# A change to a kernel

A Trainium2 kernel in raw Bass. Each change is traced through the code before it is run; then its result is given, and at the end why.

## The inputs

From the reference program:

~~~python
kernel_name = 'mk_perceiver_d1_seqx_r4_7ed362'
~~~

The reference program's inputs, by name, type and shape:

~~~text
x: float32 [1, 256, 512]
ctx_2048: float32 [1, 4096, 512]
mask_BxSx4224_bf0: bool [1, 256, 1056]
L0_xattn_wq: float32 [512, 512]
L0_xattn_wk: float32 [512, 512]
L0_xattn_wv: float32 [512, 512]
L0_xattn_wo: float32 [512, 512]
L0_attn_Wqa: float32 [512, 192]
L0_attn_g_qa: float32 [192]
L0_attn_Wqb: float32 [192, 3072]
L0_attn_Wkva: float32 [512, 192]
L0_attn_g_kva: float32 [128]
L0_attn_Wkvb: float32 [128, 4096]
L0_attn_Wo: float32 [2048, 512]
L0_ffn_router_w: float32 [512, 32]
L0_ffn_router_bias: float32 [32]
L0_ffn_w_gate: float32 [32, 512, 256]
L0_ffn_w_up: float32 [32, 512, 256]
L0_ffn_w_down: float32 [32, 256, 512]
L0_ffn_sw_gate: float32 [512, 512]
L0_ffn_sw_up: float32 [512, 512]
L0_ffn_sw_down: float32 [512, 512]
~~~

## The kernel

This version passes the check below. Parts that the changes do not touch are left out, as marked.

~~~python
from contextlib import ExitStack
import numpy as np
import concourse.bass as bass
from concourse import mybir
F32 = mybir.dt.float32
F32R = mybir.dt.float32r
ALU = mybir.AluOpType
ACT = mybir.ActivationFunctionType
AX = mybir.AxisListType.X
P = 128
T = 256
D = 512
NC = D // P
CTX = 4096
NG = CTX // 512
KEYS = CTX + T
HEADS, NOPE, ROPE, VDIM = 16, 128, 64, 128
Q_RANK, KV_RANK = 192, 128
QB = Q_RANK - P
PAIRS = HEADS // 2
E, GROUPS, TOP_GROUPS, TOP, I = 32, 8, 4, 8, 256
# ... lines 22 to 26 left out
XSCALE = 1.0 / float(np.sqrt(D))
MSCALE = float(NOPE + ROPE) ** -0.5
MASKED = -1e30
TAKEN = -3e38
T_WQ, T_WK, T_CT, T_WV, T_CN, T_WO, T_QKV, T_M = 0, 1, 2, 10, 11, 19, 20, 21
T_E = T_M + PAIRS
OFF = (0, 1280, 2304)
SLOT = 3072
X_SIZES = (1024, 1024)
Q_SIZES = (768, 768)
M_SIZES = (896, 1024)
# ... lines 38 to 52 stand in the diff
V_H = V_LN3 + 4
class Tile:
    def __init__(self, j, s):
        self.slot = s % 2
        self.loaded = (j + (s // 2 + 1)) * 16
        self.number = j * 2 + s
    def split(self, k):
        return self.number + 1 if k < 2 else self.number + (1 - T_E)
    def free(self, k):
        return self.number - 1 if k < 2 else self.number + (-1 - T_E)
def perceiver_layer(nc, x, small, wq, wk, wv, wo, ctx_t, ctx_n, w_qkv, w_rope, w_mla, w_exp, out):
    with ExitStack() as ctx:
        def sb(name, shape, dt=F32):
            return ctx.enter_context(nc.sbuf_tensor(name, shape, dt))
        def sem(name):
            return ctx.enter_context(nc.semaphore(name))
        bank = [ctx.enter_context(nc.psum_tensor(f"bank{b}", [P, 512], F32)) for b in range(8)]
        raw = sb("raw", [P, 2, SLOT])
        w_hi = sb("w_hi", [P, 2, SLOT], F32R)
        w_lo = sb("w_lo", [P, 2, SLOT], F32R)
        smalls = sb("smalls", [P, C_END])
        first_rows = sb("first_rows", [P, 2 * (D + P)])
        res = first_rows[:, :].rearrange("p (h n) -> p h n", h=2)[:, :, 0:D]
        ident = first_rows[:, D:D + P]
        zero_r = sb("zero_r", [P, P], F32R)
        xn = sb("xn", [P, 2, D])
# ... lines 79 to 104 stand in the diff
        def op(at, *shape):
            v = operands[:, at:at + int(np.prod(shape))]
            names = "abc"[:len(shape)]
            if len(shape) == 1:
                return v
# ... lines 110 to 118 stand in the diff
        kvc_hi, kvc_lo = ckr_hi[:, 0, :], ckr_lo[:, 0, :]
        kr_hi, kr_lo = ckr_hi[:, 1, :], ckr_lo[:, 1, :]
        mqk_hi, mqk_lo = op(4608, 2, 2, T), op(5632, 2, 2, T)
        mq_hi, mq_lo = mqk_hi[:, :, 0, :], mqk_lo[:, :, 0, :]
        mk_hi, mk_lo = mqk_hi[:, :, 1, :], mqk_lo[:, :, 1, :]
        mv_hi, mv_lo = op(7168, 2, 2, T), op(8192, 2, 2, T)
        mpt_hi, mpt_lo = op(9216, 2, 512), op(10240, 2, 512)
# ... lines 126 to 132 stand in the diff
        qkv_row = row(2176, 768).rearrange("p (h n) -> p h n", h=2)
        qc_row = row(640, 512).rearrange("p (h n) -> p h n", h=2)
        kvc_row = row(1408, 256).rearrange("p (h n) -> p h n", h=2)
# ... lines 136 to 158 left out
        used = [sem(f"used{k}") for k in range(3)]
        bank_full = [sem(f"bank_full{b}") for b in range(8)]
        ev_hi = sem("ev_hi")
        ev_lo = sem("ev_lo")
# ... lines 163 to 166 left out
        power_set = sem("power_set")
        var_ready = sem("var_ready")
        rstd_ready = sem("rstd_ready")
# ... lines 170 to 178 stand in the diff
        last_rope = sem("last_rope")
        rows_ready = sem("rows_ready")
        m_bias_ready = sem("m_bias_ready")
# ... lines 182 to 200 left out
        def split_hi(act, t, k, sizes, first=False):
            act.wait_ge((loaded_b if k else loaded_a)[t.slot], t.loaded)
            if not first:
                act.wait_ge(used[k], t.free(k))
            at, n = OFF[k], sizes[k]
            act.copy(w_hi[:, t.slot, at:at + n], raw[:, t.slot, at:at + n]).then_inc(hi_split[k], 1)
        def split_lo(eng, t, k, sizes):
            eng.wait_ge(hi_split[k], t.split(k))
            at, n = OFF[k], sizes[k]
            eng.tensor_tensor(w_lo[:, t.slot, at:at + n], raw[:, t.slot, at:at + n],
                              w_hi[:, t.slot, at:at + n].bitcast(F32), ALU.subtract) \
               .then_inc(lo_split[k], 1)
# ... lines 213 to 226 left out
        def out_hi(act, b, full, hi, n, rows=slice(0, P), at=0, scale=1.0):
            act.wait_ge(bank_full[b], full)
            act.activation(hi, bank[b][rows, at:at + n], ACT.Copy, scale=scale).then_inc(ev_hi, 1)
        def out_lo(dve, b, number, hi, lo, n, rows=slice(0, P), at=0):
            dve.wait_ge(ev_hi, number)
            dve.tensor_tensor(lo, bank[b][rows, at:at + n], hi.bitcast(F32), ALU.subtract) \
               .then_inc(ev_lo, 1)
        def flat(v):
            return v.rearrange("p a b -> p (a b)")
        def half(h):
            return slice(h * P, h * P + P)
        def chunks(v, b, h, rows, at, n):
            return v[rows, at:at + n, half(h)], bank[b][rows, 0:n * P].rearrange("p (c n) -> p c n", c=n)
        def half_hi(act, b, full, hi, h, n, rows=slice(0, P), at=0):
# ... lines 241 to 243 left out
        def half_lo(dve, b, number, hi, lo, h, n, rows=slice(0, P), at=0):
# ... lines 245 to 248 left out
        def tokens_hi(act, b, full, hi, h):
            for k in range(2):
                half_hi(act, b + k, full, hi, h, 2, at=2 * k)
        def tokens_lo(dve, b, number, hi, lo, h):
            for k in range(2):
                half_lo(dve, b + k, number + k, hi, lo, h, 2, at=2 * k)
# ... lines 255 to 266 left out
        def rope_keys(eng, h):
# ... lines 268 to 270 left out
            eng.tensor_tensor(kr_cos[h], raw_k, cos, ALU.mult).then_inc(kr_part, 1)
# ... lines 272 to 276 left out
            both = [P, 2, ROPE]
            eng.tensor_tensor(kr_row[:, h, :].rearrange("p (d n) -> p d n", d=2),
                              kr_cos[h].unsqueeze(1).broadcast_to(both), kr_sin[h].unsqueeze(1).broadcast_to(both),
                              ALU.add).then_inc(kr_done, 1)
        block = ctx.enter_context(nc.Block())
        @block.sync
        def _(sp):
            def load(t, src, sizes, first=False):
                for part, k, at, n in ((loaded_a, 0, 0, sizes[0]), (loaded_b, 1, sizes[0], sum(sizes[1:]))):
                    if not first:
                        sp.wait_ge(lo_split[k], t.free(k))
                    sp.dma_start(raw[:, t.slot, OFF[k]:OFF[k] + n], src[:, at:at + n]).then_inc(part[t.slot], 16)
# ... lines 289 to 296 left out
            sp.dma_start(rope_raw, w_rope[:, :, :]).then_inc(rope_w_loaded, 16)
# ... lines 298 to 314 left out
            for k, (h, at, n) in enumerate(((0, 0, 512), (1, 0, 256), (1, 256, 256))):
                sp.wait_ge(res_done, 4 + 2 * NE - 1 + k)
                sp.dma_start(out[:, h, at:at + n], res[:, h, at:at + n]).then_inc(stored, 16)
            sp.wait_ge(stored, 48)
        @block.tensor
        def _(pe):
            def product(o, a, b, start, stop, told=None):
                ins = pe.matmul(o, a[0], b[0], start=start, stop=False)
                if told is not None:
# ... lines 324 to 331 stand in the diff
                pe.wait_ge(lo_split[k], t.split(k))
            def wcols(t, at, n, rows=P):
                return w_hi[0:rows, t.slot, at:at + n], w_lo[0:rows, t.slot, at:at + n]
            def x_chunk(t, c, at=0, n=512):
                return wcols(t, OFF[c // 2] + (c % 2) * 512 + at, n)
            def transpose_half(src, h, b, ready_sem, count, told=None):
                pe.wait_ge(ready_sem, count)
                for c in range(NC):
                    ins = pe.transpose(bank[b + c // 2][:, (c % 2) * P:(c % 2) * P + P],
                                       src[:, h, c * P:c * P + P], ident)
                    if told is not None and c == 0:
                        ins.then_inc(told, 1)
                    if c % 2:
                        ins.then_inc(bank_full[b + c // 2], 1)
            def project_t(t, first_bank, told=None, split=None):
                for m in range(NC):
                    b = first_bank + m // 2
                    for c in range(NC):
                        if m == 0 and c % 2 == 0:
                            ready(t, c // 2)
                            if split is not None:
                                pe.wait_ge(ev_lo, split + c // 2)
                        ins = product(bank[b][:, (m % 2) * T:(m % 2) * T + T], x_chunk(t, c, m * P, P),
                                      (xt_hi[:, c, :], xt_lo[:, c, :]), c == 0, c == NC - 1,
                                      told if m == c == 0 else None)
                        if m == NC - 1 and c == 1:
# ... lines 358 to 379 stand in the diff
            def project_q():
                for c in range(NC):
                    if c % 2:
                        ready(Tile(0, T_WQ), c // 2)
                    else:
                        pe.wait_ge(wq_lo_split, c // 2 + 1)
                        pe.wait_ge(ev_lo, V_LN1 + 2 + c // 2)
                    for m in range(NC):
# ... lines 388 to 390 left out
                        if c == 1 and m == NC - 1:
                            ins.then_inc(used[0], 1)
# ... lines 393 to 400 left out
            for h in range(2):
                transpose_half(xn, h, 4 * h, xn_ready, h + 1)
                for _ in range(2 + 2 * h):
                    zeros(7, True)
            project_q()
            project_t(Tile(0, T_WK), 4, told=used[1])
# ... lines 407 to 423 stand in the diff
            score_group(0, 1)
# ... lines 425 to 482 stand in the diff
                pe.wait_ge(qc_ready, 2 * (h + 1))
                for c in range(2):
                    ins = pe.transpose(bank[4 + 3 * h][:, c * P:c * P + P], qc_row[:, h, c * P:c * P + P], ident)
                ins.then_inc(bank_full[4 + 3 * h], 1)
            def transpose_kv(h):
                pe.wait_ge(rows_ready, h + 1)
                pe.transpose(bank[5 + h][:, 0:P], kvc_row[:, h, :], ident)
                ins = pe.transpose(bank[5 + h][:, P:2 * P], kr_row[:, h, :], ident)
                ins.then_inc(bank_full[5 + h], 1)
            def qkv_half(h, midway):
                t = Tile(0, T_QKV)
                for c in range(NC):
                    if c % 2 == 0:
                        pe.wait_ge(ev_lo, V_LN2 + 2 * h + c // 2)
# ... lines 497 to 500 left out
                    if h == 1 and c == 1:
                        ins.then_inc(used[0], 1)
# ... lines 503 to 521 left out
            pe.wait_ge(ev_lo, V_C)
# ... lines 523 to 526 left out
            pe.wait_ge(ev_lo, V_C + 1)
# ... lines 528 to 547 left out
            def rope_scores(told=None):
                for h, at, n in ((1, 0, T), (0, T, P)):
                    for a, b in ((qr_hi, kr_hi), (qr_hi, kr_lo), (qr_lo, kr_hi)):
                        for hd in range(2):
                            rows = slice(hd * ROPE, hd * ROPE + ROPE)
                            ins = pe.matmul(bank[2 + hd][:, at:at + n], a[rows, h, :], b[rows, 0:n],
                                            start=h == 1 and a is qr_hi and b is kr_hi, stop=False,
                                            skip_group_check=True)
# ... lines 556 to 590 left out
            def pair_step(j, s, first_out=False):
# ... lines 592 to 613 left out
                normed, rope = j * 8 + 4 * s, j * 2 + (s + 2)
# ... lines 615 to 649 left out
            last = Tile(0, T_M + PAIRS - 1)
            ring = (PAIRS - 1) % 2
            def score_last():
# ... lines 653 to 661 left out
                for d in range(2):
                    for a, b in ((qr_hi, kr_hi), (qr_hi, kr_lo), (qr_lo, kr_hi)):
                        for hd in range(2):
                            h = hd ^ d
                            rows = slice(hd * ROPE, hd * ROPE + ROPE)
# ... lines 667 to 784 left out
            pe.wait_ge(ev_lo, V_H + 1)
# ... lines 786 to 799 left out
            def down_last():
                s = NE - 1
                t = Tile(0, T_E + s)
                pe.wait_ge(ev_lo, V_H + s)
                ready(t, 1)
                for h, b, at, n in ((0, 6, 0, 512), (1, 7, 0, 256), (1, 0, 256, 256)):
                    if b > 5:
                        pe.wait_ge(res_done, 2 * s + h + 1)
# ... lines 808 to 814 left out
        def _(act):
# ... lines 816 to 827 left out
            for b in range(2):
                out_hi(act, 4 + b, F45["k"], flat(k_hi[:, 2 * b:2 * b + 2, :]), 512)
            act.wait_ge(small_loaded, 16)
            act.copy(flat(rw_hi[:, :, :]), smalls[:, C_RW:C_RW + NC * E]).then_inc(consts_rounded, 1)
            act.wait_ge(rope_w_loaded, 16)
            for c in (slice(0, 2), slice(2, 4)):
                act.copy(rope_w[:, 0, c, :], rope_raw[:, c, :]).then_inc(rope_w_hi, 1)
            with act.Fori(0, NG // 2) as j:
# ... lines 836 to 880 stand in the diff
            tokens_hi(act, 4, F45["ln2"], xt_hi, 1)
            def compressed_q_hi(h):
                half_hi(act, 4 + 3 * h, (F67 if h else F45)["c"], qc_hi, h, 2)
            def compressed_kv_hi(h):
                half_hi(act, 5 + h, (F67 if h else F45)["c"], ckr_hi, h, 2)
            def rope_rows(h, g):
                b = h if g else 2 + h
                act.wait_ge(bank_full[b], (F01 if g else F23)["rope"])
                act.copy(q_raw[:, h, g * 512:g * 512 + 512], bank[b][:, :]).then_inc(q_raw_ready, 1)
# ... lines 890 to 902 left out
            def head_exps(j, s, hd):
                for i, (h, at, n) in enumerate(((1, 0, T), (0, T, P))):
# ... lines 905 to 907 left out
                    act.activation(p, p, ACT.Exp, bias=m_bias[:, k:k + 1], scale=-1.0,
                                   accum_out=m_sum[:, k:k + 1]).then_inc(m_exp, 1)
# ... lines 910 to 924 left out
            act.activation(qr_hi, bank[5][:, 0:T].rearrange("p (h n) -> p h n", h=2), ACT.Copy).then_inc(ev_hi, 1)
# ... lines 926 to 944 left out
            def last_exp(h, hd):
# ... lines 946 to 949 left out
                act.activation(p, p, ACT.Exp, bias=m_bias[:, k:k + 1], scale=-1.0,
                               accum_out=m_sum[:, k:k + 1]).then_inc(m_exp, 1)
# ... lines 952 to 1004 left out
        def _(dve):
            step = [0]
            def then(ins):
                step[0] += 1
                ins.then_inc(vec, 1)
                dve.wait_ge(vec, step[0])
# ... lines 1011 to 1017 left out
            def normalize(h, roots):
                dve.wait_ge(rstd_ready, roots)
                dve.tensor_scalar(xn[:, h, :], res[:, h, :], mean_var[:, h, 0:1], rstd[:, h:h + 1],
                                  ALU.subtract, ALU.mult).then_inc(xn_ready, 1)
            def add_to_residual(b, full, h, number):
                dve.wait_ge(bank_full[b + h], full)
                dve.tensor_tensor(res[:, h, :], bank[b + h][:, :], res[:, h, :], ALU.add) \
                   .then_inc(res_done, 1)
                dve.wait_ge(res_done, number)
# ... lines 1027 to 1042 left out
            split_pair_lo(V_Q, 2, q_hi, q_lo)
            for k in range(2):
                split_lo(dve, Tile(0, T_CT), k, X_SIZES)
            split_pair_lo(V_K, 4, k_hi, k_lo)
            dve.wait_ge(consts_rounded, 1)
            dve.tensor_tensor(flat(rw_lo[:, :, :]), smalls[:, C_RW:C_RW + NC * E],
                              flat(rw_hi[:, :, :]).bitcast(F32), ALU.subtract).then_inc(rw_split, 1)
            for k, c in enumerate((slice(0, 2), slice(2, 4))):
# ... lines 1051 to 1097 stand in the diff
                dve.tensor_scalar(xn[:, h, :], res[:, h, :], mean_var[:, h, 0:1], None, ALU.subtract) \
                   .then_inc(xn_ready, 1)
                dve.tensor_scalar(var_eps[:, h:h + 1], mean_var[:, h, 1:2], LN_EPS, None, ALU.add) \
                   .then_inc(var_ready, 1)
            def gained_q(h):
                dve.wait_ge(bank_full[2 + h], F23["qkv"])
                both = [P, 2, QB]
                dve.tensor_tensor(qc_row[:, h, 0:P], bank[2 + h][:, 0:P], smalls[:, C_GQ:C_GQ + P],
                                  ALU.mult).then_inc(qc_ready, 1)
                dve.tensor_tensor(qc_row[:, h, P:2 * P].rearrange("p (d n) -> p d n", d=2),
                                  bank[2 + h][:, P:Q_RANK].unsqueeze(1).broadcast_to(both),
                                  smalls[:, C_GQ + P:C_GQ + Q_RANK].unsqueeze(1).broadcast_to(both),
                                  ALU.mult).then_inc(qc_ready, 1)
# ... lines 1111 to 1122 left out
            def kv_rows(h):
                dve.wait_ge(rstd_ready, 5 + h)
                dve.wait_ge(kr_done, h + 1)
                dve.scalar_tensor_tensor(out=kvc_row[:, h, :], in0=qkv_row[:, h, Q_RANK:Q_RANK + KV_RANK],
                                         scalar=rstd[:, 3 + 2 * h:4 + 2 * h], in1=smalls[:, C_GKV:C_GKV + KV_RANK],
                                         op0=ALU.mult, op1=ALU.mult).then_inc(rows_ready, 1)
            def query_scales():
                roots = rstd[:, 2:6].rearrange("p (h k) -> p h k", k=2)[:, :, 0]
                then(dve.tensor_tensor(q_root[:, :], roots, rstd[:, 0:2], ALU.mult))
                dve.tensor_scalar(q_neg[:, :], q_root[:, :], -MSCALE, None, ALU.mult).then_inc(q_scale_ready, 1)
                dve.wait_ge(q_scale_ready, 1)
            def compressed_q_lo(h):
# ... lines 1135 to 1149 stand in the diff
            gained_q(0)
            scaled_rows(0)
            mean_square(0, 0)
# ... lines 1153 to 1170 left out
            def head_bias(j, s, hd):
                dve.wait_ge(bank_full[2 + hd], j * 4 + (F23["scores"] + 2 * s))
                for h, at, n in ((1, 0, T), (0, T, P)):
                    masked_scores(2 + hd, at, n, pair_probs[:, hd, at:at + n], h, 2 * hd + h)
            def head_normalize(j, s, hd):
                dve.wait_ge(m_exp, j * 8 + (4 * s + 2 * hd + 2))
                k = slice(2 * hd, 2 * hd + 2)
                dve.reciprocal(m_inv[:, k], m_sum[:, k]).then_inc(m_inv_ready, 1)
                dve.wait_ge(m_inv_ready, j * 4 + (2 * s + hd + 1))
                for h, at, n in ((1, 0, T), (0, T, P)):
                    v = pair_probs[:, hd, at:at + n]
                    dve.tensor_scalar(v, v, m_inv[:, 2 * hd + h:2 * hd + h + 1], None, ALU.mult).then_inc(m_norm, 1)
# ... lines 1183 to 1367 left out
            def last_add():
                s = NE - 1
                for h, b, full, at, n in ((0, 6, F6["moe"] + s // 2, 0, 512), (1, 7, F7["moe"] + s // 2, 0, 256),
                                          (1, 0, F01["moe"] + NE // 2, 256, 256)):
                    dve.wait_ge(bank_full[b], full)
                    dve.wait_ge(res_done, 3 + 2 * s + h)
                    dve.scalar_tensor_tensor(out=res[:, h, at:at + n], in0=bank[b][:, 0:n], scalar=weights[:, h, s:s + 1],
                                             in1=res[:, h, at:at + n], op0=ALU.mult, op1=ALU.add).then_inc(res_done, 1)
# ... lines 1376 to 1393 left out
        def _(pool):
# ... lines 1395 to 1398 left out
            pool.memset(zero_r.bitcast(F32)[:, :], 0.0).then_inc(zeroed, 1)
            pool.memset(power[:, :], -0.5).then_inc(power_set, 1)
# ... lines 1401 to 1406 stand in the diff
                root(3 + h, h, 1)
            pool.wait_ge(lo_split[1], Tile(0, T_QKV).split(1))
            split_lo(pool, Tile(0, T_M), 1, M_SIZES)
# ... lines 1410 to 1412 left out
            for pair in range(1, PAIRS):
                if pair == PAIRS // 2:
# ... lines 1415 to 1417 left out
                else:
                    pool.wait_ge(bank_full[3], F23["pt"] + 2 * (pair - 2))
# ... lines 1420 to 1422 left out
def _rope_tables():
    half = np.arange(0, ROPE, 2, dtype=np.float32) / np.float32(ROPE)
# ... lines 1425 to 1431 left out
def kernel(**inputs):
# ... lines 1433 to 1435 left out
    rows = np.zeros((P, 2, D + P), np.float32)
# ... lines 1437 to 1441 left out
    for at, table in ((C_COS, cos), (C_SIN, sin)):
# ... lines 1443 to 1470 left out
        return np.stack(np.split(w, 2, axis=axis))
# ... lines 1472 to 1490 left out
~~~

## The check

Each version is built for the chip and then run in the instruction-level simulator with its race detector on. The run must end, and the outputs must be finite and agree with the reference within bounds. A version can fail by a data race, a semaphore race, a deadlock, NaN or inf, wrong values, a read of memory that it has not written, or a refusal by the build. The simulator fills memory that was never written with NaN and refuses most reads of bytes that still belong to an earlier tile.

## Change 1, to the kernel above

~~~diff
--- before.py
+++ after.py
@@ -38,15 +38,17 @@
 E_SIZES = (1280, 1024, 768)
 C_MASK, C_COS, C_SIN, C_RW, C_BIAS, C_GQ, C_GKV, C_TIE = 0, 256, 512, 768, 896, 960, 1152, 1280
 C_END = C_TIE + 2 * GROUPS * GROUPS
-F01 = dict(ln1=1, s_even=2, s_new=6, pt_even=7, ot=11, ln2=12, rope=13, y=14, ln3=15, h_t=16, moe=16)
-F23 = dict(q=1, s_odd=2, pt_new=6, pt_odd=7, ot=11, qkv=12, rope=13, scores=14, pt=15, ln3=30, moe=30)
+F01 = dict(ln1=1, s_even=2, ln2=8, rope=9, y=10, ln3=11, h_t=12, moe=12)
+F0 = dict(s_new=6, sums=7)
+F1 = dict(tops=6, top_all=7)
+F23 = dict(q=1, s_odd=2, o=6, qkv=7, rope=8, scores=9, pt=10, ln3=25, moe=25)
 F45 = dict(ln1=1, k=2, v=3, wo=4, ln2=5, c=6)
 F4 = dict(qk=7, o_last=15, rows=16, moe=17)
 F5 = dict(rope_t=7, o=8, o_last=15, rows=16, moe=17)
-F67 = dict(pv=1, c=2, rows=11)
+F67 = dict(o=1, c=2, rows=11)
 F6 = dict(v=3, router=12, moe=13)
 F7 = dict(qk=3, score=12, moe=13)
-V_LN1, V_Q, V_K, V_V, V_PT, V_OT, V_LN2, V_C, V_M0 = 1, 5, 7, 9, 11, 29, 33, 37, 41
+V_LN1, V_Q, V_K, V_P0, V_V, V_PN, V_P1, V_OT, V_LN2, V_C, V_M0 = 1, 5, 7, 9, 12, 14, 15, 22, 26, 30, 34
 V_MLA = V_M0 + 4
 PER_PAIR = 6
 V_LN3 = V_MLA + (PAIRS - 1) * PER_PAIR + 4
@@ -79,26 +81,22 @@
         var_eps = sb("var_eps", [P, 6])
         power = sb("power", [P, 6])
         rstd = sb("rstd", [P, 6])
-        neg_max = sb("neg_max", [P, 2])
-        exp_bias = sb("exp_bias", [P, 2])
+        top_row = sb("top_row", [P, 2])
+        row_sum = sb("row_sum", [P, 2])
         weights = sb("weights", [P, 2, NE])
         xt_hi = sb("xt_hi", [P, NC, T], F32R)
         xt_lo = sb("xt_lo", [P, NC, T], F32R)
-        probs = sb("probs", [P, 2, 2, 512])
-        o_row = sb("o_row", [P, 2, D])
+        rope_raw = sb("rope_raw", [P, 4, 512])[:, :, :]
+        tops = sb("tops", [P, 4, T])
         rw_hi = sb("rw_hi", [P, NC, E], F32R)
         rw_lo = sb("rw_lo", [P, NC, E], F32R)
         stat = sb("stat", [P, 2, 6])
         mean_var = sb("mean_var", [P, 2, 2])
-        row_max = sb("row_max", [P, 2, NG + 1])
-        sums = sb("sums", [P, 2, NG + 1])
-        row_sum = sb("row_sum", [P, 2])
         row_inv = sb("row_inv", [P, 2])
         m_bias = sb("m_bias", [P, 4])
         m_sum = sb("m_sum", [P, 4])
         m_inv = sb("m_inv", [P, 4])
         rope_w = sb("rope_w", [P, 2, 4, 512], F32R)
-        rope_raw = probs[:, :, :, :].rearrange("p a b n -> p (a b) n")
         q_neg = sb("q_neg", [P, 2])
         q_root = sb("q_root", [P, 2])
         operands = sb("operands", [P, 11776], F32R)
@@ -110,9 +108,10 @@
             return v.rearrange(f"p ({' '.join(names)}) -> p {' '.join(names)}",
                                **dict(zip(names[1:], shape[1:])))
         q_hi, q_lo = op(0, NC, T), op(1024, NC, T)
-        k_hi, k_lo = op(2048, NC, T), op(3072, NC, T)
-        v_hi, v_lo = op(4096, 2, D), op(5120, 2, D)
-        pt_hi, pt_lo = op(6144, 2, 2, 512), op(8192, 2, 2, 512)
+        k_hi, k_lo = op(2064, NC, T), op(3088, NC, T)
+        v_hi, v_lo = op(4112, 2, D), op(5136, 2, D)
+        pt_hi, pt_lo = op(6272, 2, 4, T), op(8320, 2, 4, T)
+        new_pt_hi, new_pt_lo = op(10368, 2, T), op(10880, 2, T)
         ot_hi, ot_lo = op(0, NC, T), op(1024, NC, T)
         qc_hi, qc_lo = op(2048, 2, T), op(2560, 2, T)
         ckr_hi, ckr_lo = op(3072, 2, T), op(3840, 2, T)
@@ -126,7 +125,13 @@
         qr_hi, qr_lo = mpt_hi[:, :, 384:512], mpt_lo[:, :, 384:512]
         mo_hi, mo_lo = op(6656, 2, T), op(11264, 2, T)
         h_hi, h_lo = op(0, 2, 512), op(1024, 2, 512)
-        scores = sb("scores", [P, 2, KEYS])
+        score_rows = sb("score_rows", [P, 2 * KEYS])
+        scores = score_rows[:, :].rearrange("p (h n) -> p h n", h=2)
+        def by_keys(at, n):
+            return score_rows[:, at:at + n * T].rearrange("p (k t) -> p k t", t=T)
+        new_keys = by_keys(CTX * 2, 2)
+        top_pair, top, top_all = tops[:, 0:2, :], tops[:, 2, :], tops[:, 3, :]
+        total_parts = xn[:, :, :].rearrange("p h (k t) -> p (h k) t", t=T)
         def row(at, n):
             return scores[:, 0, at:at + n]
         squares = row(1664, 320), row(2944, 320)
@@ -170,9 +175,14 @@
         xn_ready = sem("xn_ready")
         s_copied = sem("s_copied")
         s_max = sem("s_max")
-        bias_ready = sem("bias_ready")
+        top_ready = sem("top_ready")
+        top_row_ready = sem("top_row_ready")
+        top_shared = sem("top_shared")
+        lowered = sem("lowered")
+        lowered_late = sem("lowered_late")
         p_ready = sem("p_ready")
-        o_ready = sem("o_ready")
+        summed = sem("summed")
+        totals = sem("totals")
         res_done = sem("res_done")
         kr_part = sem("kr_part")
         kr_done = sem("kr_done")
@@ -324,8 +334,10 @@
                     ins.then_inc(told, 1)
                 pe.matmul(o, a[0], b[1], start=False, stop=False)
                 return pe.matmul(o, a[1], b[0], start=False, stop=stop)
-            def added(o, a, b, start, stop):
-                pe.matmul(o, a[0], b[0], start=start, stop=False, skip_group_check=True)
+            def added(o, a, b, start, stop, told=None):
+                ins = pe.matmul(o, a[0], b[0], start=start, stop=False, skip_group_check=True)
+                if told is not None:
+                    ins.then_inc(told, 1)
                 pe.matmul(o, a[0], b[1], start=False, stop=False, skip_group_check=True)
                 return pe.matmul(o, a[1], b[0], start=False, stop=stop, skip_group_check=True)
             def ready(t, k):
@@ -358,22 +370,6 @@
                             ins.then_inc(used[0], 1)
                     if m % 2:
                         ins.then_inc(bank_full[b], 1)
-            def project_rows(t, a_hi, a_lo, first_bank, width=512, told=None, split=None, midway=(None, None)):
-                for h in range(2):
-                    for c in range(NC):
-                        if split is not None and c % 2 == 0:
-                            pe.wait_ge(ev_lo, split + 2 * h + c // 2)
-                        if h == 0 and c % 2 == 0:
-                            ready(t, c // 2)
-                        w = wcols(t, OFF[c // 2] + (c % 2) * width, width)
-                        ins = product(bank[first_bank + h][:, 0:width],
-                                      (a_hi[:, c, half(h)], a_lo[:, c, half(h)]), w, c == 0, c == NC - 1,
-                                      told if h == c == 0 else None)
-                        if h == 1 and c == 1:
-                            ins.then_inc(used[0], 1)
-                        if c == 1 and midway[h] is not None:
-                            midway[h]()
-                    ins.then_inc(bank_full[first_bank + h], 1)
             def zeros(b, stop):
                 pe.matmul(bank[b][:, :].rearrange("p (a b) -> p a b", a=4), zero_r[:, :],
                           zero_r[:, :].unsqueeze(1).broadcast_to([P, 4, P]), start=True, stop=stop)
@@ -407,17 +403,18 @@
             pe.wait_ge(ev_lo, V_Q + 1)
             def score_group(j, s):
                 t = Tile(j, T_CT + s)
-                for h in range(2):
-                    b = 2 * (s % 2) + h
+                for pair in range(2):
+                    b = 2 * (s % 2) + pair
                     if not isinstance(j, int):
-                        pe.wait_ge(s_copied, j * 4 + (2 * s + h - 3))
+                        pe.wait_ge(s_copied, j * 4 + (2 * s + pair - 3))
                     for c in range(NC):
-                        if h == 0 and c % 2 == 0:
+                        if pair == 0 and c % 2 == 0:
                             ready(t, c // 2)
-                        ins = product(bank[b][:, :], (q_hi[:, c, half(h)], q_lo[:, c, half(h)]),
-                                      x_chunk(t, c), c == 0, c == NC - 1,
-                                      used[1] if h == c == 0 else None)
-                        if h == 1 and c == 1:
+                        for k in range(2):
+                            ins = added(bank[b][:, k * T:k * T + T], x_chunk(t, c, (2 * pair + k) * P, P),
+                                        (q_hi[:, c, :], q_lo[:, c, :]), c == k == 0, c == NC - 1,
+                                        used[1] if pair == c == k == 0 else None)
+                        if pair == 1 and c == 1:
                             ins.then_inc(used[0], 1)
                     ins.then_inc(bank_full[b], 1)
             score_group(0, 0)
@@ -425,58 +422,114 @@
             with pe.Fori(1, NG // 2) as j:
                 score_group(j, 0)
                 score_group(j, 1)
-            for h in range(2):
-                pe.wait_ge(s_copied, 2 * (NG - 2) + h + 1)
-                for c in range(NC):
-                    ins = product(bank[h][:, 0:T], (q_hi[:, c, half(h)], q_lo[:, c, half(h)]),
-                                  (k_hi[:, c, :], k_lo[:, c, :]), c == 0, c == NC - 1,
-                                  used[1] if h == c == 0 else None)
-                ins.then_inc(bank_full[h], 1)
-            project_rows(Tile(0, T_WV), xt_hi, xt_lo, 4)
-            def transpose_probs(ring, exps, blocks=4, told=None):
+            pe.wait_ge(s_copied, 2 * (NG - 2) + 1)
+            for c in range(NC):
+                for k in range(2):
+                    ins = added(bank[0][:, k * T:k * T + T], (k_hi[:, c, half(k)], k_lo[:, c, half(k)]),
+                                (q_hi[:, c, :], q_lo[:, c, :]), c == k == 0, c == NC - 1,
+                                used[1] if c == k == 0 else None)
+            ins.then_inc(bank_full[0], 1)
+            def transpose_tops():
+                pe.wait_ge(top_ready, 1)
                 for h in range(2):
-                    pe.wait_ge(p_ready, exps + (h + 1))
-                    for k in range(blocks):
-                        ins = pe.transpose(bank[2 * ring + h][:, k * P:k * P + P],
-                                           probs[:, ring, h, k * P:k * P + P], ident)
-                        if told is not None and h == k == 0:
-                            ins.then_inc(told, 1)
-                    ins.then_inc(bank_full[2 * ring + h], 1)
-            def times_values(ring, t, number, last=False, midway=None):
+                    ins = pe.transpose(bank[1][:, half(h)], top[:, half(h)], ident)
+                ins.then_inc(bank_full[1], 1)
+            def share_tops():
+                pe.wait_ge(top_row_ready, 1)
                 for h in range(2):
-                    pe.wait_ge(ev_lo, number + h)
+                    ins = pe.transpose(bank[1][:, T + h * P:T + h * P + P],
+                                       top_row[:, h:h + 1].broadcast_to([P, P]), ident)
+                ins.then_inc(bank_full[1], 1)
+            def project_values():
+                t = Tile(0, T_WV)
+                for h in range(2):
+                    for c in range(NC):
+                        if h == 0 and c % 2 == 0:
+                            ready(t, c // 2)
+                        ins = product(bank[4 + h][:, :], (xt_hi[:, c, half(h)], xt_lo[:, c, half(h)]),
+                                      x_chunk(t, c), c == 0, c == NC - 1)
+                        if h == 1 and c == 1:
+                            ins.then_inc(used[0], 1)
+                        if h == 0 and c == 1:
+                            transpose_tops()
+                    ins.then_inc(bank_full[4 + h], 1)
+                    if h == 0:
+                        share_tops()
+            project_values()
+            out_banks = 6, 7, 2, 3
+            def context_chunk(t, k, m):
+                return x_chunk(t, k, m * P, P)
+            def times_first():
+                t = Tile(0, T_CN)
+                for k in range(4):
+                    pe.wait_ge(ev_lo, V_P0 + min(k, 2))
+                    if k % 2 == 0:
+                        ready(t, k // 2)
+                    for m in range(NC):
+                        ins = product(bank[out_banks[m]][:, 0:T], context_chunk(t, k, m),
+                                      (pt_hi[:, 0, k, :], pt_lo[:, 0, k, :]), k == 0, False,
+                                      used[1] if k == m == 0 else None)
+                    if k == 1:
+                        ins.then_inc(used[0], 1)
+                ins.then_inc(used[1], 1)
+            def times_new():
+                pe.wait_ge(ev_lo, V_PN)
+                for k in range(2):
+                    for m in range(NC):
+                        product(bank[out_banks[m]][:, 0:T], (v_hi[:, k, m * P:m * P + P], v_lo[:, k, m * P:m * P + P]),
+                                (new_pt_hi[:, k, :], new_pt_lo[:, k, :]), False, False)
+            def times_context(j, s):
+                t = Tile(j, T_CN + s)
+                pe.wait_ge(ev_lo, j * 2 + (V_P1 + s - 1))
+                for k in range(4):
+                    if k % 2 == 0:
+                        ready(t, k // 2)
+                    for m in range(NC):
+                        ins = product(bank[out_banks[m]][:, 0:T], context_chunk(t, k, m),
+                                      (pt_hi[:, s % 2, k, :], pt_lo[:, s % 2, k, :]), False, False)
+                    if k == 1:
+                        ins.then_inc(used[0], 1)
+                ins.then_inc(used[1], 1)
+            def transpose_totals():
+                pe.wait_ge(totals, 2)
+                for h in range(2):
+                    ins = pe.transpose(bank[0][:, half(h)], total_parts[:, 0, half(h)], ident)
+                ins.then_inc(bank_full[0], 1)
+            def times_last():
+                s = NG - 1
+                t = Tile(0, T_CN + s)
+                pe.wait_ge(ev_lo, V_P1 + s - 1)
+                for m in range(NC):
+                    if m == NC - 1:
+                        transpose_totals()
                     for k in range(4):
-                        if h == 0 and k % 2 == 0:
+                        if m == 0 and k % 2 == 0:
                             ready(t, k // 2)
-                        ins = product(bank[6 + h][:, :], (pt_hi[:, ring, h, k * P:k * P + P],
-                                                          pt_lo[:, ring, h, k * P:k * P + P]),
-                                      x_chunk(t, k), False, last and k == 3)
-                        if h == 1 and k == 1:
+                        ins = product(bank[out_banks[m]][:, 0:T], context_chunk(t, k, m),
+                                      (pt_hi[:, s % 2, k, :], pt_lo[:, s % 2, k, :]), False, k == 3)
+                        if m == NC - 1 and k == 1:
                             ins.then_inc(used[0], 1)
-                            if midway is not None:
-                                midway()
-                    if last:
-                        ins.then_inc(bank_full[6 + h], 1)
-                if not last:
-                    ins.then_inc(used[1], 1)
-            transpose_probs(1, 0, blocks=2, told=used[1])
-            transpose_probs(0, 2)
-            for h in range(2):
-                pe.wait_ge(ev_lo, V_PT + h)
-                for k in range(2):
-                    product(bank[6 + h][:, :], (pt_hi[:, 1, h, k * P:k * P + P], pt_lo[:, 1, h, k * P:k * P + P]),
-                            (v_hi[:, k, :], v_lo[:, k, :]), k == 0, False)
+                    ins.then_inc(bank_full[out_banks[m]], 1)
+            times_first()
+            times_new()
             with pe.Fori(0, NG // 2 - 1) as j:
-                transpose_probs(1, j * 4 + 4)
-                times_values(0, Tile(j, T_CN), j * 4 + (V_PT + 2))
-                transpose_probs(0, j * 4 + 6)
-                times_values(1, Tile(j, T_CN + 1), j * 4 + (V_PT + 4))
-            transpose_probs(1, 2 * NG)
-            times_values(0, Tile(0, T_CN + 6), V_PT + 14)
-            times_values(1, Tile(0, T_CN + 7), V_PT + 16, last=True,
-                         midway=lambda: transpose_half(o_row, 0, 0, o_ready, 1))
-            project_rows(Tile(0, T_WO), ot_hi, ot_lo, 4, told=used[1], split=V_OT,
-                         midway=(lambda: transpose_half(o_row, 1, 2, o_ready, 2), None))
+                times_context(j, 1)
+                times_context(j, 2)
+            times_last()
+            def project_out():
+                t = Tile(0, T_WO)
+                for h in range(2):
+                    for c in range(NC):
+                        if h == 0:
+                            pe.wait_ge(ev_lo, V_OT + c)
+                            if c % 2 == 0:
+                                ready(t, c // 2)
+                        ins = product(bank[4 + h][:, :], (ot_hi[:, c, half(h)], ot_lo[:, c, half(h)]),
+                                      x_chunk(t, c), c == 0, c == NC - 1, used[1] if h == c == 0 else None)
+                        if h == 1 and c == 1:
+                            ins.then_inc(used[0], 1)
+                    ins.then_inc(bank_full[4 + h], 1)
+            project_out()
             def rest(k):
                 return slice(k * QB, k * QB + QB)
             def transpose_q(h):
@@ -836,45 +889,51 @@
                 for s in range(2):
                     for k in range(2):
                         split_hi(act, Tile(j, T_CT + s + 1), k, X_SIZES)
-                    for h in range(2):
-                        b = 2 * s + h
+                    for pair in range(2):
+                        b = 2 * s + pair
                         act.wait_ge(bank_full[b], j + (F01["s_even"] if s == 0 else F23["s_odd"]))
-                        act.copy(scores[:, h, bass.ds(j * 1024 + s * 512, 512)], bank[b][:, :]) \
+                        act.copy(score_rows[:, bass.ds(j * 2048 + (s * 1024 + pair * 512), 512)], bank[b][:, :]) \
                            .then_inc(s_copied, 1)
-            for h in range(2):
-                act.wait_ge(bank_full[h], F01["s_new"])
-                act.copy(scores[:, h, CTX:KEYS], bank[h][:, 0:T]).then_inc(s_copied, 1)
             for k in range(2):
                 split_hi(act, Tile(0, T_CN), k, X_SIZES)
-            def exps(ring, at, n, sum_at):
-                for h in range(2):
-                    act.activation(probs[:, ring, h, 0:n], scores[:, h, at], ACT.Exp, bias=exp_bias[:, h:h + 1],
-                                   scale=XSCALE, accum_out=sums[:, h, sum_at]).then_inc(p_ready, 1)
-            def probs_hi(ring, full, n=512):
-                for h in range(2):
-                    out_hi(act, 2 * ring + h, full, pt_hi[:, ring, h, 0:n], n)
-            act.wait_ge(bias_ready, 1)
-            exps(1, slice(CTX, KEYS), T, slice(NG, NG + 1))
-            exps(0, slice(0, 512), 512, slice(0, 1))
+            act.wait_ge(s_max, 2 * NG + 2)
+            act.copy(flat(new_keys), bank[0][:, :]).then_inc(s_copied, 1)
+            def exps(v):
+                act.activation(v, v, ACT.Exp, scale=XSCALE).then_inc(p_ready, 1)
+            def probs_hi(ps, hi, v):
+                act.wait_ge(p_ready, ps)
+                act.activation(hi, v, ACT.Copy).then_inc(ev_hi, 1)
+            for i, (at, n) in enumerate(((0, 1), (1, 1), (2, 2))):
+                act.wait_ge(lowered, i + 1)
+                v = score_rows[:, at * T:(at + n) * T]
+                exps(v)
+                probs_hi(i + 1, flat(pt_hi[:, 0, at:at + n, :]), v)
             for b in range(2):
                 out_hi(act, 4 + b, F45["v"], v_hi[:, b, :], 512)
-            probs_hi(1, F23["pt_new"], T)
-            exps(1, slice(512, 1024), 512, slice(1, 2))
-            probs_hi(0, F01["pt_even"])
-            with act.Fori(0, NG // 2 - 1) as j:
-                for s in range(2):
-                    exps(s, bass.ds(j * 1024 + (s + 2) * 512, 512), 512, bass.ds(j * 2 + (s + 2), 1))
-                    probs_hi(1 - s, j + (F23["pt_odd"] if s == 0 else F01["pt_even"] + 1))
-                    for k in range(2):
-                        split_hi(act, Tile(j, T_CN + s + 1), k, X_SIZES)
-            probs_hi(1, F23["pt_odd"] + 3)
-            for s in (NG - 1, NG):
-                for k in range(2):
-                    split_hi(act, Tile(0, T_CN + s), k, X_SIZES)
-            tokens_hi(act, 0, F01["ot"], ot_hi, 0)
+            act.wait_ge(lowered, 4)
+            exps(flat(new_keys))
+            probs_hi(4, flat(new_pt_hi[:, :, :]), flat(new_keys))
+            split_hi(act, Tile(0, T_CN + 1), 0, X_SIZES)
+            act.wait_ge(lowered, 5)
+            act.copy(top_all, bank[1][:, T:2 * T]).then_inc(top_shared, 1)
+            exps(score_rows[:, 1024:2048])
+            probs_hi(5, flat(pt_hi[:, 1, :, :]), score_rows[:, 1024:2048])
+            split_hi(act, Tile(0, T_CN + 1), 1, X_SIZES)
+            for g in range(2, NG):
+                t = Tile(0, T_CN + g)
+                v = score_rows[:, g * 1024:g * 1024 + 1024]
+                act.wait_ge(lowered_late, g - 1)
+                exps(v)
+                split_hi(act, t, 0, X_SIZES)
+                act.wait_ge(used[1], t.free(1))
+                probs_hi(g + 4, flat(pt_hi[:, g % 2, :, :]), v)
+                split_hi(act, t, 1, X_SIZES)
+            for k in range(2):
+                split_hi(act, Tile(0, T_WO), k, X_SIZES)
+            for c, (b, full) in enumerate(((6, F67["o"]), (7, F67["o"]), (2, F23["o"]), (3, F23["o"]))):
+                out_hi(act, b, full, ot_hi[:, c, :], T)
             for k in range(2):
                 split_hi(act, Tile(0, T_QKV), k, Q_SIZES)
-            tokens_hi(act, 2, F23["ot"], ot_hi, 1)
             split_hi(act, Tile(0, T_M), 0, M_SIZES)
             tokens_hi(act, 0, F01["ln2"], xt_hi, 0)
             split_hi(act, Tile(0, T_M), 1, M_SIZES)
@@ -1051,47 +1110,77 @@
                 dve.wait_ge(rope_w_hi, k + 1)
                 dve.tensor_tensor(rope_w[:, 1, c, :], rope_raw[:, c, :], rope_w[:, 0, c, :].bitcast(F32),
                                   ALU.subtract).then_inc(rope_w_lo, 1)
+            dve.memset(top_pair, TAKEN).then_inc(s_max, 1)
             with dve.Fori(0, NG // 2) as j:
                 for s in range(2):
                     for k in range(2):
                         split_lo(dve, Tile(j, T_CT + s + 1), k, X_SIZES)
-                    for h in range(2):
-                        dve.wait_ge(s_copied, j * 4 + (2 * s + h + 1))
-                        dve.tensor_reduce(row_max[:, h, bass.ds(j * 2 + s, 1)],
-                                          scores[:, h, bass.ds(j * 1024 + s * 512, 512)], AX, ALU.max) \
+                    for pair in range(2):
+                        n = 2 * s + pair + 1
+                        dve.wait_ge(s_copied, j * 4 + n)
+                        dve.wait_ge(s_max, j * 4 + n)
+                        dve.tensor_tensor(flat(top_pair), flat(top_pair),
+                                          score_rows[:, bass.ds(j * 2048 + (s * 1024 + pair * 512), 512)], ALU.max) \
                            .then_inc(s_max, 1)
-            for h in range(2):
-                dve.wait_ge(s_copied, 2 * NG + h + 1)
-                dve.tensor_reduce(row_max[:, h, NG:NG + 1], scores[:, h, CTX:KEYS], AX, ALU.max) \
-                   .then_inc(s_max, 1)
-            dve.wait_ge(s_max, 2 * NG + 2)
-            then(dve.tensor_reduce(neg_max[:, :], row_max[:, :, :], AX, ALU.max, negate=True))
-            dve.tensor_scalar(exp_bias[:, :], neg_max[:, :], XSCALE, None, ALU.mult).then_inc(bias_ready, 1)
             for k in range(2):
                 split_lo(dve, Tile(0, T_CN), k, X_SIZES)
+            dve.wait_ge(bank_full[0], F0["s_new"])
+            dve.wait_ge(s_max, 2 * NG + 1)
+            dve.tensor_tensor(flat(top_pair), flat(top_pair), bank[0][:, :], ALU.max).then_inc(s_max, 1)
+            dve.wait_ge(s_max, 2 * NG + 2)
+            dve.tensor_tensor(top, top_pair[:, 0, :], top_pair[:, 1, :], ALU.max).then_inc(top_ready, 1)
+            dve.wait_ge(bank_full[1], F1["tops"])
+            dve.tensor_reduce(top_row[:, :], bank[1][:, 0:T].rearrange("p (h k) -> p h k", h=2), AX, ALU.max) \
+               .then_inc(top_row_ready, 1)
+            def lower(v, n):
+                both = [P, n, T]
+                dve.tensor_tensor(v, v, bank[1][:, T:2 * T].unsqueeze(1).broadcast_to(both), ALU.subtract) \
+                   .then_inc(lowered, 1)
+            def probs_lo(number, hi, lo, v):
+                dve.wait_ge(ev_hi, number)
+                dve.tensor_tensor(lo, v, hi.bitcast(F32), ALU.subtract).then_inc(ev_lo, 1)
+            def first_lo(i, at, n):
+                probs_lo(V_P0 + i, pt_hi[:, 0, at:at + n, :], pt_lo[:, 0, at:at + n, :], by_keys(at * T, n))
+            dve.wait_ge(bank_full[1], F1["top_all"])
+            lower(by_keys(0, 1), 1)
+            lower(by_keys(T, 1), 1)
+            first_lo(0, 0, 1)
+            lower(by_keys(2 * T, 2), 2)
+            first_lo(1, 1, 1)
+            first_lo(2, 2, 2)
+            dve.wait_ge(s_copied, 2 * NG + 1)
+            lower(new_keys, 2)
+            lower(by_keys(1024, 4), 4)
             for b in range(2):
                 out_lo(dve, 4 + b, V_V + b, v_hi[:, b, :], v_lo[:, b, :], 512)
-            def probs_lo(ring, number, n=512):
-                for h in range(2):
-                    out_lo(dve, 2 * ring + h, number + h, pt_hi[:, ring, h, 0:n], pt_lo[:, ring, h, 0:n], n)
-            probs_lo(1, V_PT, T)
-            probs_lo(0, V_PT + 2)
+            probs_lo(V_PN, new_pt_hi[:, :, :], new_pt_lo[:, :, :], new_keys)
+            split_lo(dve, Tile(0, T_CN + 1), 0, X_SIZES)
+            probs_lo(V_P1, pt_hi[:, 1, :, :], pt_lo[:, 1, :, :], by_keys(1024, 4))
+            split_lo(dve, Tile(0, T_CN + 1), 1, X_SIZES)
             with dve.Fori(0, NG // 2 - 1) as j:
-                for s in range(2):
-                    probs_lo(1 - s, j * 4 + (V_PT + 4 + 2 * s))
-                    for k in range(2):
-                        split_lo(dve, Tile(j, T_CN + s + 1), k, X_SIZES)
-            probs_lo(1, V_PT + 16)
-            for s in (NG - 1, NG):
-                for k in range(2):
-                    split_lo(dve, Tile(0, T_CN + s), k, X_SIZES)
-            dve.wait_ge(p_ready, 2 * (NG + 1))
-            then(dve.tensor_reduce(row_sum[:, :], sums[:, :, :], AX, ALU.add))
-            then(dve.reciprocal(row_inv[:, :], row_sum[:, :]))
-            def normalize_output(h):
-                dve.wait_ge(bank_full[6 + h], F67["pv"])
-                dve.tensor_scalar(o_row[:, h, :], bank[6 + h][:, :], row_inv[:, h:h + 1], None, ALU.mult) \
-                   .then_inc(o_ready, 1)
+                for s in (2, 3):
+                    t = Tile(j, T_CN + s)
+                    split_lo(dve, t, 0, X_SIZES)
+                    probs_lo(j * 2 + (V_P1 + s - 1), flat(pt_hi[:, s % 2, :, :]), flat(pt_lo[:, s % 2, :, :]),
+                             score_rows[:, bass.ds(j * 2048 + s * 1024, 1024)])
+                    split_lo(dve, t, 1, X_SIZES)
+            for k in range(2):
+                split_lo(dve, Tile(0, T_WO), k, X_SIZES)
+            def total_rows():
+                dve.wait_ge(summed, NG)
+                dve.tensor_tensor(total_parts[:, 0:2, :], total_parts[:, 0:2, :], total_parts[:, 2:4, :], ALU.add) \
+                   .then_inc(totals, 1)
+                dve.wait_ge(totals, 1)
+                dve.tensor_tensor(total_parts[:, 0, :], total_parts[:, 0, :], total_parts[:, 1, :], ALU.add) \
+                   .then_inc(totals, 1)
+                dve.wait_ge(bank_full[0], F0["sums"])
+                then(dve.tensor_reduce(row_sum[:, :], bank[0][:, 0:T].rearrange("p (h k) -> p h k", h=2), AX, ALU.add))
+                then(dve.reciprocal(row_inv[:, :], row_sum[:, :]))
+            def add_attended(h):
+                dve.wait_ge(bank_full[4 + h], F45["wo"])
+                dve.scalar_tensor_tensor(out=res[:, h, :], in0=bank[4 + h][:, :], scalar=row_inv[:, h:h + 1],
+                                         in1=res[:, h, :], op0=ALU.mult, op1=ALU.add).then_inc(res_done, 1)
+                dve.wait_ge(res_done, h + 1)
             def center(h):
                 then(dve.bn_stats(stat[:, h, :], res[:, h, :]))
                 then(dve.bn_aggr(mean_var[:, h, :], stat[:, h, :]))
@@ -1135,15 +1224,14 @@
                 half_lo(dve, 4 + 3 * h, V_C + h, qc_hi, qc_lo, h, 2)
             def compressed_kv_lo(h):
                 half_lo(dve, 5 + h, V_C + 2 + h, ckr_hi, ckr_lo, h, 2)
-            normalize_output(0)
-            tokens_lo(dve, 0, V_OT, ot_hi, ot_lo, 0)
-            normalize_output(1)
-            split_lo(dve, Tile(0, T_QKV), 0, Q_SIZES)
-            tokens_lo(dve, 2, V_OT + 2, ot_hi, ot_lo, 1)
-            split_lo(dve, Tile(0, T_QKV), 1, Q_SIZES)
-            add_to_residual(4, F45["wo"], 0, 1)
+            total_rows()
+            for c, b in enumerate((6, 7, 2, 3)):
+                out_lo(dve, b, V_OT + c, ot_hi[:, c, :], ot_lo[:, c, :], T)
+            for k in range(2):
+                split_lo(dve, Tile(0, T_QKV), k, Q_SIZES)
+            add_attended(0)
             center(0)
-            add_to_residual(4, F45["wo"], 1, 2)
+            add_attended(1)
             tokens_lo(dve, 0, V_LN2, xt_hi, xt_lo, 0)
             center(1)
             tokens_lo(dve, 4, V_LN2 + 2, xt_hi, xt_lo, 1)
@@ -1401,6 +1489,28 @@
             pool.wait_ge(power_set, 1)
             for h in range(2):
                 root(h + 1, h, 1)
+            def lower(g):
+                v = by_keys(g * 1024, 4)
+                pool.tensor_tensor(v, v, top_all.unsqueeze(1).broadcast_to([P, 4, T]), ALU.subtract) \
+                    .then_inc(lowered_late, 1)
+            def add_up(g):
+                pool.wait_ge(p_ready, g + 4)
+                pool.wait_ge(summed, g)
+                pool.tensor_tensor(total_parts, total_parts, by_keys(g * 1024, 4), ALU.add).then_inc(summed, 1)
+            pool.wait_ge(top_shared, 1)
+            pool.wait_ge(s_copied, 2 * NG)
+            lower(2)
+            lower(3)
+            pool.wait_ge(p_ready, 5)
+            pool.tensor_tensor(total_parts, by_keys(0, 4), by_keys(1024, 4), ALU.add).then_inc(summed, 1)
+            lower(4)
+            pool.wait_ge(summed, 1)
+            pool.tensor_tensor(total_parts[:, 0:2, :], total_parts[:, 0:2, :], new_keys, ALU.add).then_inc(summed, 1)
+            for g in range(2, NG - 3):
+                lower(g + 3)
+                add_up(g)
+            for g in range(NG - 3, NG):
+                add_up(g)
             pool.wait_ge(lo_split[0], Tile(0, T_QKV).split(0))
             split_lo(pool, Tile(0, T_M), 0, M_SIZES)
             for h in range(2):
~~~

### Trace

1. Hunks in order.
   - Constants: F01 splits into F0/F1, F23 and F67 get `o`, V numbers are redrawn.
   - Buffers: `probs`, `o_row`, `row_max`, `sums` leave. `tops`, `top_row` and a separate `rope_raw` enter.
   - `operands` views: k, v, pt move and `new_pt` is added.
   - `score_rows` becomes flat, and `total_parts` aliases `xn`.
   - Semaphores `top_ready`, `top_row_ready`, `top_shared`, `lowered`, `lowered_late`, `summed`, `totals` are added.
   - PE: scores are transposed (keys on partitions), values go to banks 6, 7, 2, 3, totals to bank 0.
   - ACT, DVE and Pool streams are rewritten to match.

2. Space. 8 KiB `probs` and 4 KiB `o_row` leave; 8 KiB `rope_raw` and 4 KiB `tops` come, and the small tiles shrink. Operand views: q 0-2048, k 2064-4112, v 4112-6160, pt 6272-10368, new_pt 10368-11392, below 11776. None of these overlap. Whether an unprinted line still names `probs` or `o_row` is not visible; no printed one does.

3. Do the split numbers agree on ACT and DVE? After k (7, 8), ACT gives group 0 as 9, 10, 11, then v 12, 13, new 14, group 1 15, groups 2-7 16-21, ot 22-25. DVE issues `first_lo` 9-11, v 12-13, V_PN 14, V_P1 15. Its loop `j * 2 + (V_P1 + s - 1)` gives 16, 17 on the first trip and 20, 21 on the last; then V_OT 22-25. V_LN2 = 26. Later constants all drop by 7, so they agree.

4. Bank counts. Bank 0: ln1 1, four even groups 2-5, new keys 6, sums 7, ln2 8. Bank 1: 2-5, `tops` 6, `top_all` 7, ln2 8. Banks 2/3: q 1, odd groups 2-5, o 6, qkv 7. Banks 4/5: ln1 1, k 2, v 3, wo 4. Banks 6/7: o 1, and `c=2` is unchanged. Every table entry matches.

5. Scores. One bank holds two column halves. `added(... c == k == 0 ...)` sets start on the first matmul only. The Trainium skill's PSUM page says this clears the bits of the whole bank, so half k=1 overwrites at c=0 and then adds. Layout: block `2 * pair + k` lands at `s * 1024 + pair * 512 + k * T`, which `by_keys(g * 1024, 4)` reads in key order. The value product pairs `context_chunk(t, k, m)` with `pt[:, ring, k, :]`, the same 128 keys. The output is [d chunk, tokens], the shape of `ot_hi`.

6. Can a score bank be overwritten before its copy? Group j,s,pair waits `j * 4 + (2 * s + pair - 3)`; at j=1, s=0, pair=0 that is 1, the copy of group 0 pair 0. The new keys wait 13, which is group 6 pair 0, the last user of bank 0. Values start in banks 2 and 3 behind `pe.wait_ge(ev_lo, V_P0 ...)`. That split follows an ACT step past `act.wait_ge(s_max, 2 * NG + 2)`, and DVE reached 18 only after s_copied 16, so banks 2 and 3 have been read.

7. The maximum. `s_max` is 1 after the memset, then 17 after sixteen updates; each update waits for its predecessor with `dve.wait_ge(s_max, j * 4 + n)`. Bank 0's update makes 18. Do ACT and DVE collide on bank 0? ACT's copy waits for 18, so DVE's bank read is over. On bank 1, PE transposes after top_ready, DVE reduces after 6, PE writes the other half after top_row_ready, and DVE lowers after 7. ACT's `top_all` copy waits `lowered` 5, which is DVE's final read of that bank half. Every pair is ordered by completion.

8. Shapes there: `top` transposed gives tokens by lanes, and reducing `p (h k)` gives [P, 2]. `top_row[:, h:h+1].broadcast_to([P, P])` transposed puts each token's maximum on every partition. Exponents use `scale=XSCALE` after subtraction. DVE's subtract has one PSUM input, within the one-input limit.

9. Pool operands: `top_all`, `score_rows`, `xn`, all SBUF. Pool writes groups 2-7 in place after top_shared and s_copied 16; DVE's max reads precede `lowered`, so they precede top_shared. ACT's exp of g waits lowered_late g-1: lower(2) gives 1, lower(7) gives 6. Sums: the first op waits p_ready 5 (three pieces, new keys, group 1), the new-key add waits summed 1, `add_up(g)` waits p_ready g+4 and summed g. The last raises summed to 8 = NG. Pool's successive writes to `total_parts` are separated by those waits.

10. Is `xn` free for the totals? Its first-layer transposes fed q and all the scores, long before p_ready 5. The next writer is `center`, after `total_rows` waited `bank_full[0]` 7, PE's completion of the read. The chain totals 1, 2, transpose, reduce, reciprocal uses a wait at each link.

11. Tile credit. used[1] is 10 at the new keys' first matmul, 11 at `times_first`'s first (tile 10 done), 12 at its end. The six `times_context` calls bring 18, and `project_out` brings 19. used[0] is 11 from `project_values`, 12 from `times_first`, 18 after group 6, 19 in `times_last` at m=3, k=1. ACT's group 2 waits used[1] 12, so `pt_hi[:, 0]` has been read by group 0's matmuls; group 3 waits 13; group 7 waits 17. `pt_lo` is written after the matching ev_hi, so it inherits that credit.

12. Deadlock question around the early part. PE stops inside `project_values` for top_ready. DVE's way there needs T_CN splits (tile 11, credit 10), already granted at the new keys. T_WV was split in the score loop. `share_tops` needs only DVE. ACT's v copies need bank_full 3, which PE reaches without any prob split. ACT's T_CN+1 second half needs used[1] 11, needing only ev_lo 9 and tile 11. No cycle.

13. Deadlock around the end. `transpose_totals` waits for DVE, which first splits T_WO. ACT's T_WO halves need credits 18, both given before `times_last`. Pool's sums need ACT's exps, already issued. `out_lo` follows `total_rows`, whose bank 0 transpose precedes the m=3 chain. T_QKV's second half needs 19 from `project_out`, which waits V_OT and T_WO only. The chain runs out.

14. Output. `ot` is unnormalised; `add_attended` multiplies bank 4+h by `row_inv[:, h]` and adds the residual, linear in the rows. res_done becomes 1, 2 as before. `project_out` waits V_OT through V_OT+3, so banks 2 and 3 are clear before qkv, and `ot` overwrites q after every score matmul finished. `score_rows` is reused for qkv only after summed 8 and V_OT.

15. Weighing. No step left an open fault. The riskiest access is ACT's read of bank 1 for `top_all` beside DVE's reads of the same bank, closed by `act.wait_ge(lowered, 5)`; next is the reuse of `xn`, closed by `dve.wait_ge(bank_full[0], F0["sums"])`. The residual risk lies in unprinted lines. The version is expected to pass.

Verdict before the run: it passes the check (chance of passing: 86 in 100).

### Result

The version passed the check.

## Why change 1 passed

A near version failed with a data race:

~~~text
PsumBankConflict: PSUM bank conflict (core 0): DVE READ(bank0) and the earlier Activation READ(bank0) both use PSUM bank 0, partitions 0-31, and nothing orders them: the earlier instruction is Activation instruction #54 and engine DVE is only synchronized with Activation instructions through #53.
Prior Instruction I-2217 : ACT TensorCopy wait:S[bank_full0]>=6 out=[dt.float32@score_rows_set+8192:[[8704, 128], [1, 512]]] in=[dt.float32@bank0_set:[[512, 128], [1, 512]]]  update:S[s_copied]++1
[cut]
~~~

From that version to this one:

~~~diff
--- before.py
+++ after.py
@@ -897,5 +897,5 @@
             for k in range(2):
                 split_hi(act, Tile(0, T_CN), k, X_SIZES)
-            act.wait_ge(bank_full[0], F0["s_new"])
+            act.wait_ge(s_max, 2 * NG + 2)
             act.copy(flat(new_keys), bank[0][:, :]).then_inc(s_copied, 1)
             def exps(v):
@@ -909,5 +909,4 @@
                 exps(v)
                 probs_hi(i + 1, flat(pt_hi[:, 0, at:at + n, :]), v)
-            act.copy(top_all, bank[1][:, T:2 * T]).then_inc(top_shared, 1)
             for b in range(2):
                 out_hi(act, 4 + b, F45["v"], v_hi[:, b, :], 512)
@@ -917,4 +916,5 @@
             split_hi(act, Tile(0, T_CN + 1), 0, X_SIZES)
             act.wait_ge(lowered, 5)
+            act.copy(top_all, bank[1][:, T:2 * T]).then_inc(top_shared, 1)
             exps(score_rows[:, 1024:2048])
             probs_hi(5, flat(pt_hi[:, 1, :, :]), score_rows[:, 1024:2048])
~~~

The weakest place is where ACT and DVE read the same PSUM bank. Both consume the new-key scores in bank 0: DVE folds `bank[0][:, :]` into `top_pair`, and ACT copies it to `new_keys`. The rule that decides is in the message (two engines, one bank, "nothing orders them"). The Trainium skill's PSUM page has the same rule and says a ScalarE read against a VectorE read also raises the collision.

In the near version ACT waited `bank_full[0], F0["s_new"]`, value 6, the same PE signal DVE waits for. PE released both, and neither waited for the other. The message shows the ACT copy with `S[bank_full0]>=6` as instruction #54, while DVE was synchronized only through #53. The message as cut does not print the DVE instruction; likely it is that max.

Here `act.wait_ge(s_max, 2 * NG + 2)` needs 18: the memset gives 1, sixteen updates give 17, and the bank 0 max itself gives 18. ACT therefore starts after DVE's read has completed.

Bank 1 had the same shape: the `top_all` copy stood before DVE's last two `lower` reads were known done. `act.wait_ge(lowered, 5)` now precedes it, and DVE makes five `lower` calls. No run shows that second pair failing (not run), since the message is for bank 0.

On a chip. No chip run of this version is shown, and a pass in the simulator leaves that open.

The trace in hindsight. The forecast was right. Step 7 decided it: it counted `s_max` to 18 and tied ACT's bank 0 copy to it, then tied the bank 1 copy to `lowered` 5. Both recount correctly. Step 15 ranked bank 1 as the riskiest; the near run failed on bank 0, which step 7 had closed. The split numbers 9 to 25, bank counts, `summed` 8 and tile credits 10 to 19 also recount. Step 14's claim about the reuse of `score_rows` for qkv rests on left-out lines, as step 2's doubt about old names does; the pass settles the names, and the reuse for the simulator only.

To carry over. When a change lets two engines consume the same PSUM bank, check that one waits on the other's completion: a shared wait on the producer does not order two readers, and reads against reads count.
